# A change to a kernel

A Trainium2 kernel in Tile. Each change is traced through the code before it is run; then its result is given, and at the end why.

## The inputs

From the reference program:

~~~python
kernel_name = 'mk_macaron_d1_jaxref_r4_9d4e77'
~~~

The reference program's inputs, by name, type and shape:

~~~text
L0_attn_x: float32 [8, 512, 256]
L0_attn_weight: float32 [4096, 256]
L0_ffn_wqkv: float32 [2, 256, 1536]
L0_ffn_q_scale: float32 [2, 64]
L0_ffn_k_scale: float32 [2, 64]
L0_ffn_wo: float32 [2, 512, 256]
L0_ffn_ln_g: float32 [2, 256]
L0_ffn_ln_b: float32 [2, 256]
L0_ffn_w1: float32 [2, 256, 1364]
L0_ffn_b1: float32 [2, 1364]
L0_ffn_w2: float32 [2, 682, 256]
L0_ffn_b2: float32 [2, 256]
~~~

## The kernel

This version passes the check below.

~~~python
from contextlib import ExitStack
import concourse.bass as bass
import concourse.tile as tile
from concourse import mybir
from concourse.masks import make_identity
from concourse._compat import with_exitstack
F32 = mybir.dt.float32
AF = mybir.ActivationFunctionType
ALU = mybir.AluOpType
AX = mybir.AxisListType
PSUM = bass.MemoryType.PSUM
P = 128
B, N, D = 8, 512, 256
NT = N // P
DEPTH, HEADS, DH, WINDOW = 2, 8, 64, 128
INNER = HEADS * DH
NPAIR = HEADS // 2
HID = int(D * 4 * 2 / 3)
NHC = -(-HID // P)
LAST = HID - (NHC - 1) * P
QK_SCALE = 8.0
AH, AHD = 16, 16
NEG = -1.0e30
NVEC = 4 + 2 * NHC
@with_exitstack
def macaron(ctx: ExitStack, tc: tile.TileContext, x, weight, wqkv, wo, w1, w2, b2, vecs, qk_scales, rotary, out):
    nc = tc.nc
    const = ctx.enter_context(tc.tile_pool(name="const", bufs=1))
    xpool = ctx.enter_context(tc.tile_pool(name="xpool", bufs=1))
    wpool = ctx.enter_context(tc.tile_pool(name="wpool", bufs=1))
    small = ctx.enter_context(tc.tile_pool(name="small", bufs=4))
    ypool = ctx.enter_context(tc.tile_pool(name="ypool", bufs=4))
    zpool = ctx.enter_context(tc.tile_pool(name="zpool", bufs=4))
    ps1 = ctx.enter_context(tc.tile_pool(name="ps1", bufs=4, space=PSUM))
    ps2 = ctx.enter_context(tc.tile_pool(name="ps2", bufs=2, space=PSUM))
    xs = []
    for b in range(B):
        xs.append(xpool.tile([P, NT, D], F32, tag=f"x{b}", name=f"x{b}"))
    def load_x(b):
        nc.sync.dma_start(out=xs[b], in_=x[b].rearrange("(t p) c -> p t c", p=P))
    def load_weights(pool, l):
        wq = pool.tile([P, 2, 3 * INNER], F32, tag=f"wqkv{l}", name=f"wqkv{l}")
        for part in range(3):
            cols = slice(part * INNER, (part + 1) * INNER)
            nc.sync.dma_start(out=wq[:, :, cols], in_=wqkv[l, :, cols].rearrange("(k p) f -> p k f", p=P))
        o = pool.tile([P, NPAIR, D], F32, tag=f"wo{l}", name=f"wo{l}")
        nc.sync.dma_start(out=o, in_=wo[l].rearrange("(k p) f -> p k f", p=P))
        up = pool.tile([P, 2, 2 * HID], F32, tag=f"w1{l}", name=f"w1{l}")
        nc.sync.dma_start(out=up, in_=w1[l].rearrange("(k p) f -> p k f", p=P))
        down = pool.tile([P, NHC, D], F32, tag=f"w2{l}", name=f"w2{l}")
        nc.gpsimd.memset(down[:, NHC - 1, :], 0.0)
        full = (NHC - 1) * P
        nc.sync.dma_start(out=down[:, : NHC - 1, :], in_=w2[l, :full, :].rearrange("(k p) f -> p k f", p=P))
        nc.sync.dma_start(out=down[:LAST, NHC - 1, :], in_=w2[l, full:, :])
        nc.sync.dma_start(out=down[LAST : LAST + 1, NHC - 1, :], in_=b2[l : l + 1, :])
        return wq, o, up, down
    load_x(0)
    weights = [load_weights(wpool, 0), None]
    tabs, vec = [], []
    for l in range(DEPTH):
        tab = const.tile([P, NT, 2, 2, DH], F32, tag=f"tab{l}", name=f"tab{l}")
        nc.scalar.dma_start(out=tab.rearrange("p t a s d -> p (t a s d)"), in_=rotary)
        sc = const.tile([P, 2, 2, DH], F32, tag=f"scales{l}", name=f"scales{l}")
        nc.scalar.dma_start(out=sc.rearrange("p a s d -> p (a s d)"), in_=qk_scales[l : l + 1, :].partition_broadcast(P))
        ve = const.tile([P, NVEC], F32, tag=f"vec{l}", name=f"vec{l}")
        nc.scalar.dma_start(out=ve, in_=vecs[l])
        vec.append(ve)
        for t in range(NT):
            nc.gpsimd.tensor_mul(tab[:, t], tab[:, t], sc)
        tabs.append(tab)
    ident = const.tile([P, P], F32, tag="ident")
    make_identity(nc, ident)
    nhalf = const.tile([P, 2 * HEADS], F32, tag="nhalf")
    nc.gpsimd.memset(nhalf, -0.5)
    mask = const.tile([P, 2, P], F32, tag="mask")
    nc.gpsimd.memset(mask, 0.0)
    nc.gpsimd.affine_select(
        out=mask[:, 0, :], in_=mask[:, 0, :], compare_op=ALU.is_ge, fill=NEG, base=0, pattern=[[1, P]], channel_multiplier=-1
    )
    nc.gpsimd.affine_select(
        out=mask[:, 1, :], in_=mask[:, 1, :], compare_op=ALU.is_ge, fill=NEG, base=0, pattern=[[-1, P]], channel_multiplier=1
    )
    def layernorm_stats(halves):
        mv = small.tile([P, NT, 2], F32, tag="mv")
        for t, pieces in enumerate(halves):
            st = small.tile([P, len(pieces), 6], F32, tag="bnst")
            for i, piece in enumerate(pieces):
                nc.vector.bn_stats(st[:, i, :], piece)
            nc.vector.bn_aggr(mv[:, t, :], st.rearrange("p a b -> p (a b)"))
        ve = small.tile([P, NT], F32, tag="ve")
        nc.vector.tensor_scalar_add(ve, mv[:, :, 1], 1e-5)
        rstd = small.tile([P, NT], F32, tag="rstd")
        nc.gpsimd.tensor_tensor(rstd, ve, nhalf[:, :NT], ALU.pow)
        return mv, rstd
    def normalize(dst, src, mv, rstd, t):
        nc.vector.tensor_scalar(dst, src, mv[:, t, 0:1], rstd[:, t : t + 1], ALU.subtract, ALU.mult)
    def layernorm(src):
        mv, rstd = layernorm_stats([[src[:, t, :]] for t in range(NT)])
        y = ypool.tile([P, NT, D], F32, tag="y")
        for t in range(NT):
            normalize(y[:, t, :], src[:, t, :], mv, rstd, t)
        return y
    def transposed(src, c):
        pt = ps1.tile([P, NT, P], F32, tag="ps1")
        for t in range(NT):
            nc.tensor.transpose(pt[:, t, :], src[:, t, c * P : (c + 1) * P], ident)
        return pt.rearrange("p t q -> p (t q)")
    def shifted(src):
        z = zpool.tile([P, N + 1], F32, tag="z")
        nc.gpsimd.memset(z[:, 0:1], 0.0)
        nc.vector.tensor_copy(z[:, 1:], transposed(src, 1))
        return z
    def attention(work, y, l):
        wqkv_sb, wo_sb = weights[l][:2]
        z0 = zpool.tile([P, N + 1], F32, tag="z")
        nc.scalar.copy(z0[:, :N], transposed(y, 0))
        z1 = shifted(y)
        y1 = ypool.tile([P, NT, D], F32, tag="y")
        kT, v = [], []
        for t in range(NT):
            tok = slice(t * P, (t + 1) * P)
            qk = ps2.tile([P, 2, INNER], F32, tag="ps2")
            vp = ps1.tile([P, INNER], F32, tag="ps1")
            for part, dst in ((0, qk[:, 0, :]), (1, qk[:, 1, :]), (2, vp)):
                for c, z in ((0, z0), (1, z1)):
                    nc.tensor.matmul(
                        dst, lhsT=z[:, tok], rhs=wqkv_sb[:, c, part * INNER : (part + 1) * INNER], start=(c == 0), stop=(c == 1)
                    )
            vt = work.tile([P, INNER], F32, tag="v", bufs=3)
            nc.scalar.copy(vt, vp)
            v.append(vt)
            t2 = work.tile([P, 2, HEADS, 2, DH // 2], F32, tag="qk", bufs=4)
            nc.scalar.activation(t2.rearrange("p s h a d -> p (s h a d)"), qk.rearrange("p s f -> p (s f)"), AF.Square)
            ss = small.tile([P, 2 * HEADS], F32, tag="ss")
            nc.vector.reduce_sum(ss, t2.rearrange("p s h a d -> p (s h) (a d)"), axis=AX.X)
            nc.vector.tensor_scalar_max(ss, ss, 1e-24)
            rn = small.tile([P, 2 * HEADS], F32, tag="rn")
            nc.gpsimd.tensor_tensor(rn, ss, nhalf, ALU.pow)
            qn = work.tile([P, 2, HEADS, 2, DH // 2], F32, tag="qk", bufs=4)
            nc.vector.tensor_mul(
                qn.rearrange("p s h a d -> p (s h) (a d)"),
                qk.rearrange("p s (h d) -> p (s h) d", d=DH),
                rn.unsqueeze(2).to_broadcast([P, 2 * HEADS, DH]),
            )
            half = DH // 2
            tb = tabs[l][:, t]
            for a in range(2):
                nc.gpsimd.tensor_mul(
                    t2[:, :, :, a, :],
                    qn[:, :, :, 1 - a, :],
                    tb[:, 1, :, a * half : (a + 1) * half].unsqueeze(2).to_broadcast([P, 2, HEADS, half]),
                )
            qf, tf = (u.rearrange("p s h a d -> p s h (a d)") for u in (qn, t2))
            nc.vector.tensor_mul(qf, qf, tb[:, 0].unsqueeze(2).to_broadcast([P, 2, HEADS, DH]))
            nc.vector.tensor_add(qn, qn, t2)
            qT = work.tile([P, NPAIR, P], F32, tag="qT", bufs=2)
            kt = work.tile([P, NPAIR, P], F32, tag="kT", bufs=3)
            for s, dst in ((0, qT), (1, kt)):
                pt = ps1.tile([P, NPAIR, P], F32, tag="ps1")
                for pr in range(NPAIR):
                    nc.tensor.transpose(pt[:, pr, :], qn[:, s, 2 * pr : 2 * pr + 2].rearrange("p h a d -> p (h a d)"), ident)
                if s == 0:
                    nc.vector.tensor_copy(dst, pt)
                else:
                    nc.scalar.copy(dst, pt)
            kT.append(kt)
            blocks = [1] if t == 0 else [0, 1]
            lo, nk = blocks[0], len(blocks)
            oT = work.tile([P, NPAIR, P], F32, tag="oT", bufs=2)
            po = ps1.tile([P, NPAIR, P], F32, tag="ps1")
            for g in range(2):
                sp = ps2.tile([P, 2, 2, 2, P], F32, tag="ps2")
                for i in range(2):
                    for j in blocks:
                        for par in range(2):
                            rows = slice(par * DH, (par + 1) * DH)
                            nc.tensor.matmul(
                                sp[:, par, i, j, :],
                                lhsT=qT[rows, 2 * g + i, :],
                                rhs=kT[t - 1 + j][rows, 2 * g + i, :],
                                start=True,
                                stop=True,
                            )
                pr_ = work.tile([P, 4, nk, P], F32, tag="p", bufs=3)
                spv = sp.rearrange("p a i j k -> p (a i) j k")[:, :, lo:, :].rearrange("p h j k -> p h (j k)")
                prv = pr_.rearrange("p h j k -> p h (j k)")
                mk = mask[:, lo:, :].rearrange("p j k -> p (j k)").unsqueeze(1).to_broadcast([P, 4, nk * P])
                nc.vector.tensor_add(prv, spv, mk)
                nmax = small.tile([P, 4], F32, tag="nmax")
                nc.vector.tensor_reduce(nmax, prv, AX.X, ALU.max, negate=True)
                rs = small.tile([P, 4], F32, tag="rs")
                for h in range(4):
                    nc.scalar.activation(
                        prv[:, h, :], prv[:, h, :], AF.Exp, bias=nmax[:, h : h + 1], accum_out=rs[:, h : h + 1]
                    )
                ri = small.tile([P, 4], F32, tag="ri")
                nc.vector.reciprocal(ri, rs)
                nc.gpsimd.tensor_mul(prv, prv, ri.unsqueeze(2).to_broadcast([P, 4, nk * P]))
                pT = work.tile([P, 4, nk, P], F32, tag="pT", bufs=2)
                for a in range(2):
                    pt = ps1.tile([P, 2, nk, P], F32, tag="ps1")
                    for i in range(2):
                        for j in range(nk):
                            nc.tensor.transpose(pt[:, i, j, :], pr_[:, 2 * a + i, j, :], ident)
                    if a == 0:
                        nc.vector.tensor_copy(pT[:, 0:2], pt)
                    else:
                        nc.scalar.copy(pT[:, 2:4], pt)
                for i in range(2):
                    for par in range(2):
                        hd = 2 * (2 * g + i) + par
                        for j in range(nk):
                            nc.tensor.matmul(
                                po[par * DH : (par + 1) * DH, 2 * g + i, :],
                                lhsT=v[t - nk + 1 + j][:, hd * DH : (hd + 1) * DH],
                                rhs=pT[:, 2 * par + i, j, :],
                                start=(j == 0),
                                stop=(j == nk - 1),
                            )
            nc.scalar.copy(oT, po)
            py = ps1.tile([P, D], F32, tag="ps1")
            for pr in range(NPAIR):
                nc.tensor.matmul(py, lhsT=oT[:, pr, :], rhs=wo_sb[:, pr, :], start=(pr == 0), stop=(pr == NPAIR - 1))
            nc.vector.tensor_add(y1[:, t, :], py, y[:, t, :])
        return y1
    def glu(work, y1, l, xb, last):
        w1_sb, w2_sb = weights[l][2:]
        z = shifted(y1)
        sh = ps1.tile([P, NT, P], F32, tag="ps1")
        for t in range(NT):
            nc.tensor.transpose(sh[:, t, :], z[:, t * P : (t + 1) * P], ident)
        mv, rstd = layernorm_stats([[y1[:, t, :P], sh[:, t, :]] for t in range(NT)])
        hn = ypool.tile([P, NT, D], F32, tag="y")
        for t in range(NT):
            normalize(hn[:, t, :P], y1[:, t, :P], mv, rstd, t)
            normalize(hn[:, t, P:], sh[:, t, :], mv, rstd, t)
        hT = []
        for c in range(2):
            h = zpool.tile([P, N + 1], F32, tag="z")
            nc.vector.tensor_scalar(
                h[:, :N], transposed(hn, c), vec[l][:, c : c + 1], vec[l][:, 2 + c : 3 + c], ALU.mult, ALU.add
            )
            hT.append(h)
        us = []
        for m in range(NHC):
            n = P if m < NHC - 1 else LAST
            if m % 2 == 0:
                u2 = work.tile([P, 2, N], F32, tag="u", bufs=3)
                us.append(u2)
            u = us[-1][:, m % 2, :]
            if n < P:
                nc.gpsimd.memset(u, 1.0)
            ag = ps2.tile([P, 2, N], F32, tag="ps2")
            for s in (1, 0):
                for c in range(2):
                    at = s * HID + m * P
                    nc.tensor.matmul(
                        ag[:n, s, :], lhsT=w1_sb[:, c, at : at + n], rhs=hT[c][:, :N], start=(c == 0), stop=(c == 1)
                    )
            gl = work.tile([P, N], F32, tag="gl", bufs=2)
            bias = vec[l][:, 4:].rearrange("p (s m) -> p s m", s=2)
            nc.scalar.activation(gl[:n], ag[:n, 1, :], AF.Gelu, bias=bias[:n, 1, m : m + 1])
            nc.vector.scalar_tensor_tensor(u[:n], ag[:n, 0, :], bias[:n, 0, m : m + 1], gl[:n], ALU.add, ALU.mult)
        y2 = ypool.tile([P, NT, D], F32, tag="y")
        for t in range(NT):
            py = ps1.tile([P, D], F32, tag="ps1")
            for m in range(NHC):
                nc.tensor.matmul(
                    py,
                    lhsT=us[m // 2][:, m % 2, t * P : (t + 1) * P],
                    rhs=w2_sb[:, m, :],
                    start=(m == 0),
                    stop=(m == NHC - 1),
                )
            nc.vector.tensor_add(y2[:, t, :], py, y1[:, t, :])
            if last:
                nc.vector.scalar_tensor_tensor(xb[:, t, :], y2[:, t, :], 0.5, xb[:, t, :], ALU.mult, ALU.add)
        return y2
    def ffn(store):
        with tc.tile_pool(name="work", bufs=2) as work, tc.tile_pool(name="w_1", bufs=1) as w_1:
            weights[1] = load_weights(w_1, 1)
            for b in range(B):
                if not store and b + 1 < B:
                    load_x(b + 1)
                y = layernorm(xs[b])
                for l in range(DEPTH):
                    y1 = attention(work, y, l)
                    y = glu(work, y1, l, xs[b], l == DEPTH - 1)
                if store:
                    nc.sync.dma_start(out=out[b].rearrange("(t p) c -> p t c", p=P), in_=xs[b])
    def global_attention():
        with tc.tile_pool(name="gwork", bufs=2) as work, tc.tile_pool(name="gw", bufs=1) as gw:
            wa = []
            for hp in range(AH // 2):
                w = gw.tile([P, 2, 2, D], F32, tag=f"wa{hp}", name=f"wa{hp}")
                for c in range(2):
                    nc.sync.dma_start(
                        out=w[:, c],
                        in_=weight[hp * 2 * D : (hp + 1) * 2 * D, :].rearrange("(h c p) f -> c p h f", h=2, p=P)[c],
                    )
                wa.append(w)
            for b in range(B):
                y = layernorm(xs[b])
                zT = []
                for c in range(2):
                    z = zpool.tile([P, N + 1], F32, tag="z")
                    nc.vector.tensor_copy(z[:, :N], transposed(y, c))
                    zT.append(z)
                hT = work.tile([P, AH // 4, N], F32, tag="hT", bufs=2)
                for t in range(NT):
                    pad = work.tile([P, AH, 32], F32, tag="pad", bufs=2)
                    nc.gpsimd.memset(pad, 0.0)
                    nc.gpsimd.tensor_copy(pad[:, :, :AHD], y[:, t, :].rearrange("p (h d) -> p h d", d=AHD))
                    pt = ps1.tile([P, AH // 4, P], F32, tag="ps1")
                    for g in range(AH // 4):
                        nc.tensor.transpose(pt[:, g, :], pad[:, 4 * g : 4 * g + 4, :].rearrange("p h d -> p (h d)"), ident)
                    nc.scalar.copy(hT[:, :, t * P : (t + 1) * P], pt)
                for hp in range(AH // 2):
                    es, ris = [], []
                    rsum = small.tile([P, 2, NT], F32, tag="rsum")
                    for i in range(2):
                        e = work.tile([P, NT, N], F32, tag="e", bufs=4)
                        es.append(e)
                    for s in range(NT):
                        for i in range(2):
                            h = 2 * hp + i
                            rows = slice(32 * (h % 4), 32 * (h % 4) + AHD)
                            sp = ps1.tile([P, N], F32, tag="ps1")
                            nc.tensor.matmul(
                                sp, lhsT=hT[rows, h // 4, s * P : (s + 1) * P], rhs=hT[rows, h // 4, :], start=True, stop=True
                            )
                            nc.scalar.activation(
                                es[i][:, s, :], sp, AF.Exp, scale=1.0 / AHD**0.5, accum_out=rsum[:, i, s : s + 1]
                            )
                    rinv = small.tile([P, 2, NT], F32, tag="rinv")
                    nc.vector.reciprocal(rinv, rsum)
                    xw = work.tile([P, NT, 2, D], F32, tag="xw", bufs=2)
                    for s in range(NT):
                        pv = ps1.tile([P, 2 * D], F32, tag="ps1")
                        for c in range(2):
                            nc.tensor.matmul(
                                pv,
                                lhsT=zT[c][:, s * P : (s + 1) * P],
                                rhs=wa[hp][:, c].rearrange("p h f -> p (h f)"),
                                start=(c == 0),
                                stop=(c == 1),
                            )
                        nc.vector.tensor_copy(xw[:, s].rearrange("p h f -> p (h f)"), pv)
                    for i in range(2):
                        for t in range(NT):
                            pa = ps2.tile([P, D], F32, tag="ps2")
                            for s in range(NT):
                                nc.tensor.matmul(
                                    pa, lhsT=es[i][:, s, t * P : (t + 1) * P], rhs=xw[:, s, i, :], start=(s == 0), stop=(s == NT - 1)
                                )
                            nc.vector.scalar_tensor_tensor(
                                xs[b][:, t, :], pa, rinv[:, i, t : t + 1], xs[b][:, t, :], ALU.mult, ALU.add
                            )
    ffn(False)
    global_attention()
    ffn(True)
def _rotary():
    import numpy as np
    f32 = np.float32
    idx = np.arange(0, DH, 2, dtype=f32)
    inv_freq = (f32(1.0) / f32(10000.0) ** (idx / f32(DH))).astype(f32)
    t = np.arange(N, dtype=f32)
    freqs = (t[:, None] * inv_freq[None, :]).astype(f32)
    freqs = np.concatenate([freqs, freqs], axis=-1)
    base = ((idx + f32(0.4 * DH)) / f32(1.4 * DH)).astype(f32)
    power = ((t - f32(N // 2)) / f32(WINDOW // 2)).astype(f32)
    scale = (base[None, :] ** power[:, None]).astype(f32)
    scale = np.concatenate([scale, scale], axis=-1)
    cos, sin = np.cos(freqs), np.sin(freqs)
    sin = np.concatenate([-sin[:, : DH // 2], sin[:, DH // 2 :]], axis=-1)
    tab = np.stack([cos * scale * f32(QK_SCALE), cos / scale, sin * scale * f32(QK_SCALE), sin / scale], axis=1)
    return np.ascontiguousarray(tab.reshape(NT, P, 4 * DH).transpose(1, 0, 2).reshape(P, NT * 4 * DH).astype(f32))
def kernel(**inputs):
    import numpy as np
    import concourse.bacc as bacc
    from concourse.bass_utils import run_bass_kernel_spmd
    a = {k.replace("L0_ffn_", "").replace("L0_attn_", ""): np.ascontiguousarray(v) for k, v in inputs.items()}
    def by_partition(u):
        n = -(-u.shape[1] // P)
        u = np.pad(u, ((0, 0), (0, n * P - u.shape[1])))
        return u.reshape(DEPTH, n, P).transpose(0, 2, 1)
    vecs = np.concatenate([by_partition(u) for u in (a["ln_g"], a["ln_b"], a["b1"][:, :HID], a["b1"][:, HID:])], axis=2)
    qs, ks, half = a["q_scale"], a["k_scale"], DH // 2
    scales = np.concatenate([qs, ks, qs[:, half:], qs[:, :half], ks[:, half:], ks[:, :half]], axis=1)
    arrays = {
        "x": a["x"],
        "weight": a["weight"],
        "wqkv": a["wqkv"],
        "wo": a["wo"],
        "w1": a["w1"],
        "w2": a["w2"],
        "b2": a["b2"],
        "vecs": np.ascontiguousarray(vecs),
        "qk_scales": np.ascontiguousarray(scales),
        "rotary": _rotary(),
    }
    nc = bacc.Bacc("TRN2", target_bir_lowering=False, num_devices=1)
    feeds, args = {}, []
    for name, v in arrays.items():
        feeds[f"in_{name}_dram"] = v
        args.append(nc.dram_tensor(f"in_{name}_dram", v.shape, mybir.dt.from_np(v.dtype), kind="ExternalInput").ap())
    args.append(nc.dram_tensor("out_dram", a["x"].shape, F32, kind="ExternalOutput").ap())
    with tile.TileContext(nc) as tc:
        macaron(tc, *args)
    r = run_bass_kernel_spmd(nc, [feeds], core_ids=[0])
    return r.results[0]["out_dram"]
~~~

## The check

Each version is built for the chip and then run in the instruction-level simulator with its race detector on. The run must end, and the outputs must be finite and agree with the reference within bounds. A version can fail by a data race, a semaphore race, a deadlock, NaN or inf, wrong values, a read of memory that it has not written, or a refusal by the build. The simulator fills memory that was never written with NaN and refuses most reads of bytes that still belong to an earlier tile. Tile gives a tile its slot at its first write; tiles of one tag take their slots in the order in which the code first writes them, while other ready work may be reordered; a deadlock over slots is found when the kernel is built.

## Change 1, to the kernel above

~~~diff
--- before.py
+++ after.py
@@ -21,6 +21,7 @@
 QK_SCALE = 8.0
 AH, AHD = 16, 16
 NEG = -1.0e30
+LAG = 1
 NVEC = 4 + 2 * NHC
 @with_exitstack
 def macaron(ctx: ExitStack, tc: tile.TileContext, x, weight, wqkv, wo, w1, w2, b2, vecs, qk_scales, rotary, out):
@@ -29,8 +30,8 @@
     xpool = ctx.enter_context(tc.tile_pool(name="xpool", bufs=1))
     wpool = ctx.enter_context(tc.tile_pool(name="wpool", bufs=1))
     small = ctx.enter_context(tc.tile_pool(name="small", bufs=4))
-    ypool = ctx.enter_context(tc.tile_pool(name="ypool", bufs=4))
-    zpool = ctx.enter_context(tc.tile_pool(name="zpool", bufs=4))
+    ypool = ctx.enter_context(tc.tile_pool(name="ypool", bufs=2))
+    zpool = ctx.enter_context(tc.tile_pool(name="zpool", bufs=2))
     ps1 = ctx.enter_context(tc.tile_pool(name="ps1", bufs=4, space=PSUM))
     ps2 = ctx.enter_context(tc.tile_pool(name="ps2", bufs=2, space=PSUM))
     xs = []
@@ -55,6 +56,7 @@
         nc.sync.dma_start(out=down[LAST : LAST + 1, NHC - 1, :], in_=b2[l : l + 1, :])
         return wq, o, up, down
     load_x(0)
+    load_x(1)
     weights = [load_weights(wpool, 0), None]
     tabs, vec = [], []
     for l in range(DEPTH):
@@ -94,9 +96,9 @@
         return mv, rstd
     def normalize(dst, src, mv, rstd, t):
         nc.vector.tensor_scalar(dst, src, mv[:, t, 0:1], rstd[:, t : t + 1], ALU.subtract, ALU.mult)
-    def layernorm(src):
+    def layernorm(src, k=""):
         mv, rstd = layernorm_stats([[src[:, t, :]] for t in range(NT)])
-        y = ypool.tile([P, NT, D], F32, tag="y")
+        y = ypool.tile([P, NT, D], F32, tag=f"y{k}", name="y")
         for t in range(NT):
             normalize(y[:, t, :], src[:, t, :], mv, rstd, t)
         return y
@@ -105,19 +107,19 @@
         for t in range(NT):
             nc.tensor.transpose(pt[:, t, :], src[:, t, c * P : (c + 1) * P], ident)
         return pt.rearrange("p t q -> p (t q)")
-    def shifted(src):
-        z = zpool.tile([P, N + 1], F32, tag="z")
+    def shifted(src, k):
+        z = zpool.tile([P, N + 1], F32, tag=f"z{k}", name="z")
         nc.gpsimd.memset(z[:, 0:1], 0.0)
         nc.vector.tensor_copy(z[:, 1:], transposed(src, 1))
         return z
-    def attention(work, y, l):
+    def attention(work, k, y, l):
         wqkv_sb, wo_sb = weights[l][:2]
-        z0 = zpool.tile([P, N + 1], F32, tag="z")
+        z0 = zpool.tile([P, N + 1], F32, tag=f"z{k}", name="z0")
         nc.scalar.copy(z0[:, :N], transposed(y, 0))
-        z1 = shifted(y)
-        y1 = ypool.tile([P, NT, D], F32, tag="y")
-        kT, v = [], []
-        for t in range(NT):
+        z1 = shifted(y, k)
+        y1 = ypool.tile([P, NT, D], F32, tag=f"y{k}", name="y1")
+        kT, v = {}, {}
+        def front(t):
             tok = slice(t * P, (t + 1) * P)
             qk = ps2.tile([P, 2, INNER], F32, tag="ps2")
             vp = ps1.tile([P, INNER], F32, tag="ps1")
@@ -126,17 +128,17 @@
                     nc.tensor.matmul(
                         dst, lhsT=z[:, tok], rhs=wqkv_sb[:, c, part * INNER : (part + 1) * INNER], start=(c == 0), stop=(c == 1)
                     )
-            vt = work.tile([P, INNER], F32, tag="v", bufs=3)
+            vt = work.tile([P, INNER], F32, tag=f"v{k}", name="vt", bufs=3)
             nc.scalar.copy(vt, vp)
-            v.append(vt)
-            t2 = work.tile([P, 2, HEADS, 2, DH // 2], F32, tag="qk", bufs=4)
+            v[t] = vt
+            t2 = work.tile([P, 2, HEADS, 2, DH // 2], F32, tag="t2", bufs=1)
             nc.scalar.activation(t2.rearrange("p s h a d -> p (s h a d)"), qk.rearrange("p s f -> p (s f)"), AF.Square)
             ss = small.tile([P, 2 * HEADS], F32, tag="ss")
             nc.vector.reduce_sum(ss, t2.rearrange("p s h a d -> p (s h) (a d)"), axis=AX.X)
             nc.vector.tensor_scalar_max(ss, ss, 1e-24)
             rn = small.tile([P, 2 * HEADS], F32, tag="rn")
             nc.gpsimd.tensor_tensor(rn, ss, nhalf, ALU.pow)
-            qn = work.tile([P, 2, HEADS, 2, DH // 2], F32, tag="qk", bufs=4)
+            qn = work.tile([P, 2, HEADS, 2, DH // 2], F32, tag=f"qn{k}", name="qn", bufs=1)
             nc.vector.tensor_mul(
                 qn.rearrange("p s h a d -> p (s h) (a d)"),
                 qk.rearrange("p s (h d) -> p (s h) d", d=DH),
@@ -153,8 +155,10 @@
             qf, tf = (u.rearrange("p s h a d -> p s h (a d)") for u in (qn, t2))
             nc.vector.tensor_mul(qf, qf, tb[:, 0].unsqueeze(2).to_broadcast([P, 2, HEADS, DH]))
             nc.vector.tensor_add(qn, qn, t2)
-            qT = work.tile([P, NPAIR, P], F32, tag="qT", bufs=2)
-            kt = work.tile([P, NPAIR, P], F32, tag="kT", bufs=3)
+            return qn
+        def scores(t, qn):
+            qT = work.tile([P, NPAIR, P], F32, tag=f"qT{k}", name="qT", bufs=1)
+            kt = work.tile([P, NPAIR, P], F32, tag=f"kT{k}", name="kt", bufs=2)
             for s, dst in ((0, qT), (1, kt)):
                 pt = ps1.tile([P, NPAIR, P], F32, tag="ps1")
                 for pr in range(NPAIR):
@@ -163,11 +167,11 @@
                     nc.vector.tensor_copy(dst, pt)
                 else:
                     nc.scalar.copy(dst, pt)
-            kT.append(kt)
+            kT[t] = kt
             blocks = [1] if t == 0 else [0, 1]
             lo, nk = blocks[0], len(blocks)
-            oT = work.tile([P, NPAIR, P], F32, tag="oT", bufs=2)
-            po = ps1.tile([P, NPAIR, P], F32, tag="ps1")
+            probs = []
+            rsum = small.tile([P, HEADS], F32, tag="rs")
             for g in range(2):
                 sp = ps2.tile([P, 2, 2, 2, P], F32, tag="ps2")
                 for i in range(2):
@@ -181,22 +185,25 @@
                                 start=True,
                                 stop=True,
                             )
-                pr_ = work.tile([P, 4, nk, P], F32, tag="p", bufs=3)
+                pr_ = work.tile([P, 4, nk, P], F32, tag=f"p{k}", name="pr_", bufs=2)
                 spv = sp.rearrange("p a i j k -> p (a i) j k")[:, :, lo:, :].rearrange("p h j k -> p h (j k)")
                 prv = pr_.rearrange("p h j k -> p h (j k)")
                 mk = mask[:, lo:, :].rearrange("p j k -> p (j k)").unsqueeze(1).to_broadcast([P, 4, nk * P])
                 nc.vector.tensor_add(prv, spv, mk)
                 nmax = small.tile([P, 4], F32, tag="nmax")
                 nc.vector.tensor_reduce(nmax, prv, AX.X, ALU.max, negate=True)
-                rs = small.tile([P, 4], F32, tag="rs")
                 for h in range(4):
+                    hd = 4 * g + 2 * (h % 2) + h // 2
                     nc.scalar.activation(
-                        prv[:, h, :], prv[:, h, :], AF.Exp, bias=nmax[:, h : h + 1], accum_out=rs[:, h : h + 1]
+                        prv[:, h, :], prv[:, h, :], AF.Exp, bias=nmax[:, h : h + 1], accum_out=rsum[:, hd : hd + 1]
                     )
-                ri = small.tile([P, 4], F32, tag="ri")
-                nc.vector.reciprocal(ri, rs)
-                nc.gpsimd.tensor_mul(prv, prv, ri.unsqueeze(2).to_broadcast([P, 4, nk * P]))
-                pT = work.tile([P, 4, nk, P], F32, tag="pT", bufs=2)
+                probs.append(pr_)
+            return probs, rsum
+        def values(t, probs):
+            nk = min(t, 1) + 1
+            po = ps1.tile([P, HEADS, DH], F32, tag="ps1")
+            for g, pr_ in enumerate(probs):
+                pT = work.tile([P, 4, nk, P], F32, tag="pT", bufs=1)
                 for a in range(2):
                     pt = ps1.tile([P, 2, nk, P], F32, tag="ps1")
                     for i in range(2):
@@ -211,32 +218,54 @@
                         hd = 2 * (2 * g + i) + par
                         for j in range(nk):
                             nc.tensor.matmul(
-                                po[par * DH : (par + 1) * DH, 2 * g + i, :],
-                                lhsT=v[t - nk + 1 + j][:, hd * DH : (hd + 1) * DH],
-                                rhs=pT[:, 2 * par + i, j, :],
+                                po[:, hd, :],
+                                lhsT=pT[:, 2 * par + i, j, :],
+                                rhs=v[t - nk + 1 + j][:, hd * DH : (hd + 1) * DH],
                                 start=(j == 0),
                                 stop=(j == nk - 1),
                             )
-            nc.scalar.copy(oT, po)
+            return po
+        def project(t, po, rsum):
+            rinv = small.tile([P, HEADS], F32, tag="ri")
+            nc.vector.reciprocal(rinv, rsum)
+            o = work.tile([P, HEADS, DH], F32, tag="o", bufs=1)
+            nc.vector.tensor_mul(o, po, rinv.unsqueeze(2).to_broadcast([P, HEADS, DH]))
+            pt = ps1.tile([P, NPAIR, P], F32, tag="ps1")
+            for pr in range(NPAIR):
+                nc.tensor.transpose(pt[:, pr, :], o[:, 2 * pr : 2 * pr + 2, :].rearrange("p h d -> p (h d)"), ident)
+            oT = work.tile([P, NPAIR, P], F32, tag="oT", bufs=1)
+            nc.scalar.copy(oT, pt)
             py = ps1.tile([P, D], F32, tag="ps1")
             for pr in range(NPAIR):
                 nc.tensor.matmul(py, lhsT=oT[:, pr, :], rhs=wo_sb[:, pr, :], start=(pr == 0), stop=(pr == NPAIR - 1))
             nc.vector.tensor_add(y1[:, t, :], py, y[:, t, :])
+        qn = front(0)
+        yield
+        for t in range(NT):
+            probs, rsum = scores(t, qn)
+            yield
+            if t + 1 < NT:
+                qn = front(t + 1)
+                yield
+            po = values(t, probs)
+            yield
+            project(t, po, rsum)
         return y1
-    def glu(work, y1, l, xb, last):
+    def glu(work, k, y1, l, xb, last):
         w1_sb, w2_sb = weights[l][2:]
-        z = shifted(y1)
+        z = shifted(y1, k)
         sh = ps1.tile([P, NT, P], F32, tag="ps1")
         for t in range(NT):
             nc.tensor.transpose(sh[:, t, :], z[:, t * P : (t + 1) * P], ident)
         mv, rstd = layernorm_stats([[y1[:, t, :P], sh[:, t, :]] for t in range(NT)])
-        hn = ypool.tile([P, NT, D], F32, tag="y")
+        hn = ypool.tile([P, NT, D], F32, tag=f"y{k}", name="hn")
         for t in range(NT):
             normalize(hn[:, t, :P], y1[:, t, :P], mv, rstd, t)
             normalize(hn[:, t, P:], sh[:, t, :], mv, rstd, t)
+        yield
         hT = []
         for c in range(2):
-            h = zpool.tile([P, N + 1], F32, tag="z")
+            h = zpool.tile([P, N + 1], F32, tag=f"z{k}", name="h")
             nc.vector.tensor_scalar(
                 h[:, :N], transposed(hn, c), vec[l][:, c : c + 1], vec[l][:, 2 + c : 3 + c], ALU.mult, ALU.add
             )
@@ -257,11 +286,12 @@
                     nc.tensor.matmul(
                         ag[:n, s, :], lhsT=w1_sb[:, c, at : at + n], rhs=hT[c][:, :N], start=(c == 0), stop=(c == 1)
                     )
-            gl = work.tile([P, N], F32, tag="gl", bufs=2)
             bias = vec[l][:, 4:].rearrange("p (s m) -> p s m", s=2)
-            nc.scalar.activation(gl[:n], ag[:n, 1, :], AF.Gelu, bias=bias[:n, 1, m : m + 1])
-            nc.vector.scalar_tensor_tensor(u[:n], ag[:n, 0, :], bias[:n, 0, m : m + 1], gl[:n], ALU.add, ALU.mult)
-        y2 = ypool.tile([P, NT, D], F32, tag="y")
+            nc.scalar.activation(u[:n], ag[:n, 1, :], AF.Gelu, bias=bias[:n, 1, m : m + 1])
+            nc.vector.scalar_tensor_tensor(u[:n], ag[:n, 0, :], bias[:n, 0, m : m + 1], u[:n], ALU.add, ALU.mult)
+            if m % 2 == 1:
+                yield
+        y2 = ypool.tile([P, NT, D], F32, tag=f"y{k}", name="y2")
         for t in range(NT):
             py = ps1.tile([P, D], F32, tag="ps1")
             for m in range(NHC):
@@ -275,19 +305,34 @@
             nc.vector.tensor_add(y2[:, t, :], py, y1[:, t, :])
             if last:
                 nc.vector.scalar_tensor_tensor(xb[:, t, :], y2[:, t, :], 0.5, xb[:, t, :], ALU.mult, ALU.add)
+            if t % 2 == 1:
+                yield
         return y2
     def ffn(store):
+        def stream(work, k, batches):
+            for b in batches:
+                y = layernorm(xs[b], k)
+                yield
+                for l in range(DEPTH):
+                    y1 = yield from attention(work, k, y, l)
+                    y = yield from glu(work, k, y1, l, xs[b], l == DEPTH - 1)
+                if store:
+                    nc.sync.dma_start(out=out[b].rearrange("(t p) c -> p t c", p=P), in_=xs[b])
         with tc.tile_pool(name="work", bufs=2) as work, tc.tile_pool(name="w_1", bufs=1) as w_1:
             weights[1] = load_weights(w_1, 1)
-            for b in range(B):
-                if not store and b + 1 < B:
-                    load_x(b + 1)
-                y = layernorm(xs[b])
-                for l in range(DEPTH):
-                    y1 = attention(work, y, l)
-                    y = glu(work, y1, l, xs[b], l == DEPTH - 1)
-                if store:
-                    nc.sync.dma_start(out=out[b].rearrange("(t p) c -> p t c", p=P), in_=xs[b])
+            if not store:
+                for b in range(2, B):
+                    load_x(b)
+            first, second = stream(work, 0, range(0, B, 2)), stream(work, 1, range(1, B, 2))
+            for _ in range(LAG):
+                next(first)
+            live = [second, first]
+            while live:
+                for s in list(live):
+                    try:
+                        next(s)
+                    except StopIteration:
+                        live.remove(s)
     def global_attention():
         with tc.tile_pool(name="gwork", bufs=2) as work, tc.tile_pool(name="gw", bufs=1) as gw:
             wa = []
@@ -300,10 +345,11 @@
                     )
                 wa.append(w)
             for b in range(B):
-                y = layernorm(xs[b])
+                k = b % 2
+                y = layernorm(xs[b], k)
                 zT = []
                 for c in range(2):
-                    z = zpool.tile([P, N + 1], F32, tag="z")
+                    z = zpool.tile([P, N + 1], F32, tag=f"z{k}", name="z")
                     nc.vector.tensor_copy(z[:, :N], transposed(y, c))
                     zT.append(z)
                 hT = work.tile([P, AH // 4, N], F32, tag="hT", bufs=2)
~~~

### Trace

**Step 1. The diff, hunk by hunk.**
- `LAG = 1` is a new constant, read in `ffn`.
- `ypool` and `zpool` go from 4 to 2 buffers, with tags split into `y{k}` and `z{k}` for k = 0, 1.
- `load_x(1)` is issued early, and `range(2, B)` loads the rest.
- `layernorm`, `shifted`, `attention` and `glu` take `k`. The last two become generators.
- Work tags: `v{k}` 3, `t2` 1 (shared), `qn{k}` 1, `qT{k}` 1, `kT{k}` 2, `p{k}` 2, `pT` 1, `o` 1, `oT` 1. `gl` is gone.
- The `values` matmul swaps operands, so `po` is `[P, HEADS, DH]`, held over a yield. Normalization moves to `project`, with `rsum` of `[P, HEADS]`.
- `glu` writes Gelu straight into `u` and yields after odd `m` and odd `t`.
- `ffn` drives two streams with `live = [second, first]`.
- `global_attention` uses k = b % 2.

**Step 2. SBUF space.** In bytes per partition, the old `work` is v 6144 + qk 16384 + qT 4096 + kT 6144 + oT 4096 + p 12288 + pT 8192 + u 12288 + gl 4096 = 73728. The new one is v 12288 + t2 4096 + qn 8192 + qT 4096 + kT 8192 + p 16384 + pT 4096 + o 2048 + oT 2048 + u 12288 = 73728. `ypool` stays at 4 × 4096 and `zpool` at 4 × 2052. In `small`, `rs` and `ri` grow from 16 to 32 bytes, inside one 32-byte pad. The footprint does not change, so space is no ground for refusal.

**Step 3. Does the head index of the new sums match?** In `prv` the head axis is (a i), so par = h // 2 and i = h % 2. `hd = 4 * g + 2 * (h % 2) + h // 2` equals `2 * (2 * g + i) + par`, the index used in `values`. For g = 1, h = 2: hd = 5 in both. The two agree.

**Step 4. The new `po` matmul.** `lhsT=pT[:, 2 * par + i, j, :]` is keys by queries and `rhs=v[...]` is keys by 64, so `po[:, hd, :]` is queries by 64. Eight heads of 64 fp32 fill 2048 bytes, one bank. Each head's group is finished (j = 0, then j = nk − 1) before the next opens in disjoint columns. The Trainium skill's PSUM page says a `first_mm` clears bits and not data over the bank, so finished heads keep their values. `project` multiplies by `rinv` per head and transposes pairs, which gives `oT` the row order that `wo_sb[:, pr, :]` had before.

**Step 5. Per-stream tags.** `y0` with two slots: y in A, y1 in B, hn in A (y last read in `project(3)`, emitted earlier), y2 in A (hn last read by `transposed(hn, 1)`). The next layer's y1 takes B after the last `tensor_add` that reads the old y1. `z0`: z0, z1, then glu's z after `front(3)`, then h, h, each after its slot's last reader in code. `v0`: `front(t + 1)` comes before `values(t)`, so v[t−1], v[t], v[t+1] are live, three slots. `kT0` needs t and t−1, two slots. `p0` allocates two in `scores`, freed by `values` before the next `scores`. `qn0` is freed in `scores(t)` before `front(t + 1)`. None of these waits on later code.

**Step 6. Shared tags in attention.** `t2` is written and last read inside one `front`. `pT`, `o` and `oT` begin and end inside one segment. `rs` lives from `scores` to `project`, at most one per stream, against 4. In `ps1`, `po` crosses a yield, so up to two slots are held and two stay free. `pt`, `py` and `vp` in between are freed by their own copies. No cycle appears.

**Step 7. The driver by hand.** `for _ in range(LAG): next(first)` runs one segment of `first`. Each round then runs segment r of `second`, followed by segment r + 1 of `first`. Segment 1 is `layernorm`. Attention yields once after `front(0)`, then three times for each of t = 0, 1, 2 and twice for t = 3: 1 + 9 + 2 = 12 yields, segments 2 to 13. Segment 14 is `project(3)` and glu up to its first yield. Segment 15 covers hT and m = 0, 1; segment 16 m = 2, 3; segment 17 m = 4, 5; segment 18 y2 for t = 0, 1; segment 19 t = 2, 3. `second` is never a whole segment behind by more than that alternation.

**Step 8. Is the tag `u` split per stream?** The allocation `u2 = work.tile([P, 2, N], F32, tag="u", bufs=3)` lies between two hunks. The line offset is +29 at both ends, so it is unchanged: one shared tag, three slots. HID = 682, NHC = 6, so each glu needs three `u` tiles at m = 0, 2, 4.

**Step 9. When is a `u` tile released?** Its readers are `lhsT=us[m // 2][:, m % 2, t * P : (t + 1) * P]` for every t. The last use of tile 0 is at t = 3, in segment 19.

**Step 10. The order of first writes of `u`.** From step 7 the code order is:
1. first, segment 15: F0, slot 0.
2. second, segment 15: S0, slot 1.
3. first, segment 16: F1, slot 2.
4. second, segment 16: S1, with no free slot.
5. first, segment 17: F2.
6. second, segment 17: S2.

S1 needs the release of F0, S0 or F1. F0 and F1 are freed only after `first`'s y2 matmuls for every t; those for t = 2 and 3 need `ps1` slots, and the four are held by `py` tiles whose groups still have to read F2 or, in `second`, S1. F2 is the fifth first write of the tag and comes behind S1. S0 is freed only after `second`'s y2 matmuls for every t, and those for t = 2 and 3 wait for `ps1` slots in the same way. The cycle S1 → F0 → F2 → S1 is closed.

**Step 11. Could reordering break it?** Other ready work may move, but first writes of one tag keep code order, so F2 cannot pass S1. The early `nc.gpsimd.memset(u, 1.0)` at m = 5 touches tile F2 too, so it also stands behind S1. The in-place Gelu merely makes the ACTIVATE the first writer. This arises in the first pass, batches 0 and 1, layer 0, before any output.

**Step 12. Remaining places.** `load_x` covers 0, 1 and 2 to 7 once each. In-place Gelu then `scalar_tensor_tensor` on `u[:n]` matches element by element. `global_attention` runs sequentially with `y{k}` and `z{k}`, at most two z per batch. No further fault appears.

**Step 13. Weighing.** One fault stands, and it is certain on every schedule: two interleaved glu phases need six `u` tiles from three slots, and neither stream can finish its three. A lag of one segment makes the phases overlap. The slot deadlock should be reported while the kernel is built, before any numerical check.

Verdict before the run: it deadlocks (chance of passing: 4 in 100).

### Result

The version deadlocked.

~~~text
DeadlockException: Deadlock detected!
Tile u2_1405 (needed by I-1411, InstActivation from kernel.py::290) is waiting for a slot of tag 'u' of pool 'work' (bufs=3); all of that tag's slots are held by u2_1346, u2_1375, u2_1390.
Tile ag_1421 (needed by I-1422, InstMatmult from kernel.py::286) is waiting for a slot of tag 'ps2' of pool 'ps2' (bufs=2); all of that tag's slots are held by ag_1406, ag_1413.
Tile py_1486 (needed by I-1487, InstMatmult from kernel.py::298) is waiting for a slot of tag 'ps1' of pool 'ps1' (bufs=4); all of that tag's slots are held by py_1453, py_1461, py_1470, py_1478.
If the tiles on a line above must be live at the same time, raise bufs= for their tag or give some of them another tag.
  line 454, in kernel: with tile.TileContext(nc) as tc:
~~~

## Trying a fix

Step 10 found this fault: `u2_1405` is its S1, and the three holders `u2_1346`, `u2_1375` and `u2_1390` are F0, S0 and F1. The line at fault is `LAG = 1`; a repair can separate the two streams' `u` lifetimes within three slots.

~~~diff
--- before.py
+++ after.py
@@ -22,5 +22,5 @@
 AH, AHD = 16, 16
 NEG = -1.0e30
-LAG = 1
+LAG = 9
 NVEC = 4 + 2 * NHC
 @with_exitstack
~~~

A batch takes 37 segments; `u` lives through 15 to 19 and 33 to 37. Disjoint lifetimes need a lag of at least 5 and at most 14, so 9 leaves margin on both sides, across batches too. SBUF stays as it was, whereas three more 4096-byte tiles would add 12288 bytes. `second`'s attention now meets `first`'s glu; at most two `po` tiles leave two `ps1` slots free. A hidden numerical or race fault remains the risk. Chance of passing: 90 in 100.

The patched version passed the check.

The run confirms that a lag of 9 removes the cycle over `u` and that no further fault shows; the limits 5 and 14 were counted, not run, and the patched version was not run on a chip. Those limits keep the whole lifetimes apart in the nearest gap, which is stricter than a repair must be: by the same count a lag of 3 already puts all three of `first`'s first writes before `second`'s, and a lag of 16 still puts all three of `second`'s before `first`'s next set. The patch cures the fault. It gives up overlap between the two streams' `u` phases, and nine segments of the first stream are emitted before the second stream's first one. Both streams remain interleaved.

## Why change 1 failed

The deciding rule comes from the check's own text: tiles of one tag are first written in code order, so a tile that waits for a slot holds back every later tile of its tag. Before the change, each `glu` was emitted whole before the next, so its three tiles fitted the three slots and their release needed no write of the next set.

On a chip. The build stops while the instructions are being ordered, so no program exists and nothing reaches a chip.

The trace in hindsight. Steps 8, 9 and 10 decided it, and they hold: one shared tag, release only after the y2 matmuls, and the order of first writes. Step 7's segment count also set the lag of the patched version.

Step 8 rested on a line between two hunks, but that line is printed in the passing kernel and the offsets show no line added or lost; the message's tag and bufs=3 confirm it. The deadlock did not test the head-index and `po` steps; the patched version, which keeps those lines, passed. The trace named no second fault, and none showed.

To carry over. When a change interleaves two streams written as generators, list every tag they still share, count the tiles each stream must hold before its first release, and write out the first writes in the driver's order. Where a set's tiles are released only once the set is complete, each first write that a set still needs must find a slot that is free or that an already complete set will release; where one stream's set alone fills the slots, all of that set's first writes must come before the other stream's first one; a lag at least as long as the segments over which the set is held, and short enough to miss the next set, keeps the sets apart.
